# A change to a kernel

A Trainium2 kernel in raw Bass. Each change is traced through the code before it is run; then its result is given, and at the end why.

## The inputs

The reference program's inputs, by name, type and shape:

~~~text
x: float32 [100000, 128]
src: int32 [25000]
dst: int32 [25000]
edge_attr_3: float32 [25000, 3]
L0_gnn_W1: float32 [128, 128]
L0_gnn_att1: float32 [256]
L0_gnn_b1: float32 [128]
L0_gnn_W2: float32 [128, 128]
L0_gnn_att2: float32 [256]
L0_gnn_b2: float32 [128]
L0_gnn_prelu_a: float32 []
L1_gnn_W1: float32 [131, 128]
L1_gnn_b1: float32 [128]
L1_gnn_W2: float32 [128, 128]
L1_gnn_b2: float32 [128]
L1_gnn_gamma: float32 [128]
L1_gnn_beta: float32 [128]
~~~

## The kernel

This version passes the check below. Parts that the changes do not touch are left out, as marked.

~~~python
import concourse.bass as bass
import concourse.mybir as mybir
from contextlib import ExitStack
F32 = mybir.dt.float32
F16 = mybir.dt.float16
I32 = mybir.dt.int32
ALU = mybir.AluOpType
ACT = mybir.ActivationFunctionType
AX = mybir.AxisListType
P = 128
N = 100000
D = 128
# ... lines 13 to 21 left out
W = 132
EPS = 1e-5
# ... lines 24 to 29 left out
G = 7
C = T // G
DP = 125
DG = 10
# ... lines 34 to 51 left out
    def after(self, ins):
        ins.then_inc(self.sem, 1)
        self.eng.wait_ge(self.sem, self.next())
def over_chunks(eng, body, tallies=()):
    turns = C // 2 - 1
    with eng.Fori(0, turns, 1) as i:
        for tally, each in tallies:
            tally.loop(i, 2 * each)
        body(i * 2, 0, False)
        body(i * 2 + 1, 1, False)
    for tally, each in tallies:
        tally.end(turns, 2 * each)
    body(C - 2, 0, False)
    body(C - 1, 1, True)
def turns(eng, n, depth, body, tallies=()):
    warm = depth + depth % 2
    def live(c):
        return [0 <= c - k < n for k in range(depth + 1)]
    for c in range(warm):
        body(c, c // 2, c % 2, live(c))
    pairs = (n - warm) // 2
    with eng.Fori(0, pairs, 1) as i:
        for tally, each in tallies:
            tally.loop(i, 2 * each)
        for slot in range(2):
            body(i * 2 + (warm + slot), i + warm // 2, slot, [True] * (depth + 1))
    for tally, each in tallies:
        tally.end(pairs, 2 * each)
    for c in range(n, n + depth):
        body(c, c // 2, c % 2, live(c))
def wait(eng, sem, value):
    if not isinstance(value, int) or value > 0:
        eng.wait_ge(sem, value)
def squares(nc, fin, rows, less_mean, unused, total):
    for g, place in enumerate(unused):
        ins = nc.scalar.activation(place, rows[:, g, :], ACT.Square, bias=less_mean[:, g:g + 1],
                                   accum_out=total[:, g:g + 1])
    fin.after(ins)
def semaphore(nc, ctx, name):
# ... lines 91 to 107 left out
        big = sb("big", [P, T + 1, W])
        psum = ctx.enter_context(nc.psum_tensor("psum", [P, 8, 512], F32))
        ps = [psum[:, n, :] for n in range(8)]
# ... lines 111 to 115 left out
        before = sb("before", [P, P])
# ... lines 117 to 119 left out
        eps = sb("eps", [P, 1])
        eps_sq = sb("eps_sq", [P, 1])
        beta_mean = sb("beta_mean", [P, 1])
        alpha = sb("alpha", [P, 1])
        drop = sb("drop", [P, 1])
# ... lines 125 to 159 left out
        B = dict(locals())
# ... lines 161 to 175 left out
def setup(nc, B):
    with phase(nc) as ctx:
        def sem(name):
            return semaphore(nc, ctx, name)
        key_i = [ctx.enter_context(nc.sbuf_tensor(f"key_i{n}", [P, T], I32)) for n in range(2)]
        prev_i = ctx.enter_context(nc.sbuf_tensor("prev_i", [P, T], I32))
        wt = [ctx.enter_context(nc.sbuf_tensor(f"wt{n}", [P, P], F32)) for n in range(2)]
        att_bc = [ctx.enter_context(nc.sbuf_tensor(f"att_bc{n}", [P, P], F32)) for n in range(4)]
# ... lines 184 to 190 left out
        weights_up, turned, copied, rows_up, absent_row, stored = (
            sem(n) for n in ("weights_up", "turned", "copied", "rows_up", "absent_row", "stored"))
        pool_own = sem("pool_own")
        block = ctx.enter_context(nc.Block())
        rows_, ps = B["rows_"], B["ps"]
# ... lines 196 to 264 left out
            fin.after(nc.vector.tensor_scalar(B["drop"][:, :], B["alpha"][:, :], -1.0, 1.0, ALU.mult, ALU.add))
# ... lines 266 to 268 left out
            fin.after(nc.vector.scalar_tensor_tensor(out=hid_row[:, 0:D], in0=junk[:, :], scalar=B["drop"][:, 0:1],
                                                     in1=rows_["b1"][:, :], op0=ALU.mult, op1=ALU.add))
# ... lines 271 to 277 left out
        def _(pe):
# ... lines 279 to 284 left out
            for n in range(4):
                last = nc.tensor.matmul(ps[2][:, n * P:n * P + P], att_bc[n][:, :], wt[n // 2][:, :],
# ... lines 287 to 291 left out
def counting(nc, B):
    with phase(nc) as ctx:
        def sb(name, shape, dt=F32):
            return ctx.enter_context(nc.sbuf_tensor(name, shape, dt))
        def sem(name):
            return semaphore(nc, ctx, name)
        ps = B["ps"]
# ... lines 299 to 324 left out
        with phase(nc) as c2:
            made, own, ready, used, summed, ranked, start_up, stored = (
                semaphore(nc, c2, "c_" + n)
# ... lines 328 to 384 left out
            def _(pe):
# ... lines 386 to 390 left out
                with pe.Fori(0, T // 4, 1) as i:
                    for j in range(4):
                        pe.wait_ge(ready, i * 4 + j + 1)
                        for sums, his in acc:
                            last = nc.tensor.matmul(sums, oh_lo[j][:, :], oh_hi[j][:, his], start=False, stop=False)
                        last.then_inc(used, 1)
                for sums, his in acc:
                    last = nc.tensor.matmul(sums, zero16[:, 0:P], zero16[:, 0:his.stop - his.start], start=False, stop=True)
                last.then_inc(summed, 1)
                pe.wait_ge(own, 13)
                nc.tensor.matmul(ps[2][:, 0:1], B["before"][:, :], upto[:, HI - 1:HI], start=True, stop=True)\
                  .then_inc(ranked, 1)
        with phase(nc) as c2:
            def sem2(name):
                return semaphore(nc, c2, name)
            own, diag_up, lo_up, hot_up, lo_hot_up, earlier_up, done = (
# ... lines 407 to 448 left out
            def _(act):
                def digit(t, slot):
                    act.wait_ge(lo_up, t)
                    act.wait_ge(own, 1)
                    nc.scalar.activation(diag[slot][:, :], B["ident16"][:, :], ACT.Copy,
                                         scale=lo["s"][:, bass.ds(t, 1)]).then_inc(diag_up, 1)
                digit(0, 0)
                with act.Fori(0, T // 4, 1) as i:
                    for j in range(4):
# ... lines 458 to 460 left out
                        for sums, his in pieces(B, 0):
                            last = nc.scalar.activation(so_far[j % 2][:, his], sums, ACT.Copy)
# ... lines 463 to 465 left out
            def _(pe):
                acc, at_start, at_count = pieces(B, 0), pieces(B, 2), [pieces(B, bank) for bank in (4, 6)]
                pe.wait_ge(own, 1)
                for sums, his in acc:
                    last = nc.tensor.matmul(sums, zero16[:, 0:P], zero16[:, 0:his.stop - his.start], start=True, stop=True)
# ... lines 471 to 476 left out
                with pe.Fori(0, T // 4, 1) as i:
                    for j in range(4):
# ... lines 479 to 484 left out
                        for sums, his in acc:
                            last = nc.tensor.matmul(sums, oh_lo[j][:, :], oh_hi[j][:, his],
# ... lines 487 to 489 left out
                        for place, his in at_start:
                            nc.tensor.matmul(place, lo_hot16[j][:, :], start_hi16[:, his], start=True, stop=False)
                            last = nc.tensor.matmul(place, lo_hot16[j][:, :], start_lo16[:, his], start=False, stop=True)
                        last.then_inc(start_up, 1)
                        pe.wait_ge(count_taken, t + 1)
                        for place, his in at_count[s]:
                            nc.tensor.matmul(place, lo_hot[j][:, :], so_far[s][:, his], start=True, stop=False)
                            last = nc.tensor.matmul(place, twins[j][:, :], oh_hi[j][:, his], start=False, stop=True)
# ... lines 498 to 548 left out
    fin.after(nc.vector.tensor_tensor(spare[:, :], values, q["new"][:, :], ALU.mult))
# ... lines 550 to 552 left out
    fin.after(nc.vector.scalar_tensor_tensor(out=out[:, :], in0=q["runs"][:, :], scalar=B["ps"][turn][:, 0:1],
                                             in1=out[:, :], op0=ALU.mult, op1=ALU.add))
def propagate_pe(pe, nc, B, o, spare, sent, came, turn):
    pe.wait_ge(sent, turn)
    nc.tensor.matmul(B["ps"][turn][:, 0:1], B["orders"][o]["from_before"][:, :], spare[:, 0:1],
                     start=True, stop=True).then_inc(came, 1)
def order_flags(nc, B, o):
    q, ps = B["orders"][o], B["ps"]
    key = B["dst_key"] if o == "d" else B["s_key"]
    with phase(nc) as ctx:
        def sem(name):
            return semaphore(nc, ctx, name)
# ... lines 565 to 569 left out
        first, last = key[:, 0:1], key[:, T - 1:T]
# ... lines 571 to 578 left out
            fin.after(nc.vector.tensor_tensor(q["new"][:, :], key[:, :], q["prev"][:, :], ALU.not_equal))
# ... lines 580 to 604 left out
    fin.after(nc.vector.scalar_tensor_tensor(out=out, in0=spare, scalar=0.2, in1=spare, op0=ALU.mult, op1=ALU.max))
def running_sums(nc, B, o, scale, name):
    q, big = B["orders"][o], B["big"]
    with phase(nc) as ctx:
        def sem(n):
            return semaphore(nc, ctx, name + n)
        own, act_scaled, pool_scaled, summed, extra_up = (
# ... lines 612 to 652 left out
            nc.tensor.matmul(B["ps"][0][:, 0:W], q["from_later"][:, :], big[:, 0, :], start=True, stop=True)\
              .then_inc(extra_up, 1)
def conv_edges(nc, B, layer):
    q, big, ps = B["orders"]["d"], B["big"], B["ps"]
    ai, aj, top, ex, tmp = B["ai"], B["aj"], B["top"], B["ex"], B["tmp"]
    with phase(nc) as ctx:
        def sem(n):
            return semaphore(nc, ctx, f"e{layer}_" + n)
        if layer == 0:
# ... lines 662 to 667 left out
            def _(sp):
                table = B["x_dst"].rearrange("(p t) d -> p t d", t=T)
                def load(c, slot, last):
                    sp.wait_ge(free, c + 1)
                    sp.dma_start(ring[slot][:, :, :], table[:, bass.ds(c * G, G), :]).then_inc(inn[slot], 16)
                over_chunks(sp, load)
            @block.vector
            def _(dve):
                dve.sem_inc(free, 2)
                dve.sem_inc(ai_up, 1)
                def dots(c, slot, last):
                    dve.wait_ge(ai_up, c + 1)
                    for g in range(G):
                        at = bass.ds(c * G + g, 1)
                        ins = nc.vector.scalar_tensor_tensor(out=junk[0][:, g, :], in0=row(big[:, at, 0:D]), scalar=1.0,
                                                       in1=B["rows_"]["wi1"][:, :], op0=ALU.mult, op1=ALU.mult,
                                                       accum_out=ai[:, at])
# ... lines 685 to 687 left out
                    for g in range(G):
                        at = bass.ds(c * G + g, 1)
                        ins = nc.vector.scalar_tensor_tensor(out=junk[1][:, g, :], in0=ring[slot][:, g, :], scalar=1.0,
                                                             in1=B["rows_"]["wj1"][:, :], op0=ALU.mult, op1=ALU.mult,
                                                             accum_out=aj[:, at])
# ... lines 693 to 726 left out
    with phase(nc) as ctx:
        def sem(n):
            return semaphore(nc, ctx, f"m{layer}_" + n)
        own, cols_up, rows_up, shifted, exp_up = (sem(n) for n in ("own", "cols", "rows", "shifted", "exp"))
        diag = [ctx.enter_context(nc.sbuf_tensor(f"m{layer}_diag{n}", [P, P], F32)) for n in range(2)]
# ... lines 732 to 766 left out
        def _(pe):
            pe.wait_ge(cols_up, 1)
            for n in range(2):
                last = nc.tensor.matmul(ps[n][:, 0:P], B["ones"][:, :], diag[n][:, :], start=True, stop=True)
# ... lines 771 to 776 left out
    with phase(nc) as ctx:
        fixed, stored = (semaphore(nc, ctx, n) for n in (f"w{layer}_fixed", f"w{layer}_stored"))
# ... lines 779 to 794 left out
def by_source(nc, B):
    with phase(nc) as ctx:
        def sem(n):
            return semaphore(nc, ctx, "b_" + n)
# ... lines 799 to 846 left out
def conv_nodes(nc, B, layer):
    q, big, ps, tmp = B["orders"]["s"], B["big"], B["ps"], B["tmp"]
    ai, coef, top, ex = B["ai"], B["coef"], B["top"], B["ex"]
    with phase(nc) as ctx:
        def sem(n):
            return semaphore(nc, ctx, f"n{layer}_" + n)
# ... lines 853 to 877 left out
    with phase(nc) as ctx:
        def sem(n):
            return semaphore(nc, ctx, f"a{layer}_" + n)
# ... lines 881 to 909 left out
def bank_rows(ps, first):
    return [ps[first + g // 4][:, (g % 4) * D:(g % 4) * D + D] for g in range(G)]
# ... lines 912 to 916 left out
def first_rows(nc, B):
    ps, rows_ = B["ps"], B["rows_"]
    with phase(nc) as ctx:
        def sem(n):
            return semaphore(nc, ctx, "h_" + n)
        def sb(n, shape):
            return ctx.enter_context(nc.sbuf_tensor("h_" + n, shape, F32))
        own, fixed, turned, copied, product, biased, active, dotted = (
            sem(n) for n in ("own", "fixed", "turned", "copied", "product", "biased", "active", "dotted"))
        stored = [sem(f"stored{n}") for n in range(2)]
        aj_stored, kept = sem("aj_stored"), sem("kept")
        full = [sb(f"full{n}", [P, G, W]) for n in range(2)]
        flipped = [sb(f"flipped{n}", [P, G * D]) for n in range(2)]
        inverse = [sb(f"inverse{n}", [P, G]) for n in range(2)]
        pre = [sb(f"pre{n}", [P, G, D]) for n in range(2)]
        below = [sb(f"below{n}", [P, G, D]) for n in range(2)]
# ... lines 933 to 937 left out
        def _(dve):
# ... lines 939 to 941 left out
            def body(c, pair, slot, live):
                newest, second, third = live
                other = 1 - slot
# ... lines 945 to 949 left out
                if third:
# ... lines 951 to 967 left out
                    nc.vector.tensor_copy(B["ai2_s"][:, bass.ds(c * G - 2 * G, G)], hid[slot][:, :, D]).then_inc(kept, 1)
# ... lines 969 to 979 left out
        def _(pe):
            def body(c, pair, slot, live):
                if not live[0]:
                    return
                pe.wait_ge(fixed, c + 1)
                for g, o in enumerate(bank_rows(ps, 2 * slot)):
                    ins = nc.tensor.transpose(o, full[slot][:, g, 0:D], B["ident"][:, :])
                ins.then_inc(turned, 1)
                pe.wait_ge(copied, c + 1)
                wait(pe, biased, c - 1)
                for g, o in enumerate(bank_rows(ps, 4 + 2 * slot)):
                    ins = nc.tensor.matmul(o, flipped[slot][:, g * D:g * D + D], B["w1s"][:, :], start=True, stop=True)
                ins.then_inc(product, 1)
            turns(pe, C, 2, body)
        @block.scalar
        def _(act):
            def body(c, pair, slot, live):
                other = 1 - slot
                if live[0]:
                    act.wait_ge(turned, c + 1)
                    wait(act, product, c - 1)
                    nc.scalar.activation(flipped[slot][:, 0:4 * D], ps[2 * slot][:, 0:4 * D], ACT.Copy)
                    nc.scalar.activation(flipped[slot][:, 4 * D:G * D], ps[2 * slot + 1][:, 0:3 * D], ACT.Copy)\
                        .then_inc(copied, 1)
                if live[1]:
                    act.wait_ge(biased, c)
                    nc.scalar.activation(below[other][:, :, :], pre[other][:, :, :], ACT.Relu, scale=-1.0)\
                        .then_inc(active, 1)
            turns(act, C, 2, body)
        @block.sync
        def _(sp):
            table = B["hidden"][0:EP, :].rearrange("(p t) c -> p t c", t=T)
            def body(c, slot, last):
                sp.wait_ge(dotted, c + 1)
                sp.dma_start(table[:, bass.ds(c * G, G), :], hid[slot][:, :, :]).then_inc(stored[slot], 16)
            over_chunks(sp, body)
            sp.dma_start(B["hidden_aj"][0:EP, :].rearrange("(p t) c -> p (t c)", t=T), aj_s[:, :]).then_inc(aj_stored, 16)
            sp.wait_ge(aj_stored, 16)
            for n in range(2):
                sp.wait_ge(stored[n], 16 * (C // 2))
def wide(ap, g):
    return ap.rearrange("p (a d) -> p a d", a=1).to_broadcast([ap.shape[0], g, D])
class BareRows:
    def __init__(self, nc, ctx, B, name):
        self.nc, self.B, self.n = nc, B, BARE_CHUNKS[name]
        order = list(BARE_CHUNKS)
        assert sum(BARE_CHUNKS.values()) == DC and self.n % 2 == 0
        self.first = sum(BARE_CHUNKS[k] for k in order[:order.index(name)])
        def sem(n):
            return semaphore(nc, ctx, f"z{name}_" + n)
        def sb(n, shape):
            return ctx.enter_context(nc.sbuf_tensor(f"z{name}_" + n, shape, F32))
        self.own, self.act_own, self.x_free, self.below_up, self.clipped, self.mean_up, self.var_up = (
            sem(n) for n in ("own", "act_own", "x_free", "below_up", "clipped", "mean_up", "var_up"))
        self.roots_up, self.roots_turned, self.roots_row, self.factor_up, self.u_up, self.u_var_up, self.done, self.spread_up = (
            sem(n) for n in ("roots_up", "roots_turned", "roots_row", "factor_up", "u_up", "u_var_up", "done", "spread_up"))
        self.x_in, self.stored = ([sem(f"{n}{k}") for k in range(2)] for n in ("x_in", "stored"))
        self.x, self.v, self.result = ([sb(f"{n}{k}", [DP, DG, D]) for k in range(2)] for n in ("x", "v", "result"))
        self.below = sb("below", [DP, DG, D])
        self.factor, self.unused = ([B["ps"][first + g // 4][0:DP, (g % 4) * D:(g % 4) * D + D] for g in range(DG)]
                                    for first in (0, 3))
        self.mean = [sb(f"mean{k}", [DP, DG]) for k in range(2)]
        self.sum, self.squares, self.u_sum, self.u_mean, self.u_squares, self.u_dev, self.u_inv = (
            sb(n, [DP, DG]) for n in ("sum", "squares", "u_sum", "u_mean", "u_squares", "u_dev", "u_inv"))
        self.dev, self.inv = sb("dev", [DP, 2, DG]), sb("inv", [DP, 4, 32])
        self.spread, self.inv_row = sb("spread", [P, DG, D]), sb("inv_row", [P, DP])
    def vector(self, dve):
        v, B = self.nc.vector, self.B
        fin = Finished(dve, self.own)
        b2, beta = B["rows_"]["b2"][0:DP, :], B["rows_"]["beta"][0:DP, :]
        v.memset(self.inv[:, :, :], 0.0)
        v.memset(self.spread[64:P, :, :], 0.0)
        for g in range(DG):
            v.tensor_scalar(self.spread[0:32, g, :], B["ones"][0:32, :], B["ident"][0:32, g:g + 1], None, ALU.mult)
            ins = v.tensor_scalar(self.spread[32:64, g, :], B["rows_"]["gamma"][32:64, :], B["ident"][32:64, 32 + g:33 + g],
                                  None, ALU.mult)
# ... lines 1056 to 1145 stand in the diff
            flat = table[self.first * rows:(self.first + self.n) * rows, :].rearrange("(c p g) d -> c p g d", p=DP, g=DG)
            return flat[bass.ds(c, 1), :, :, :].rearrange("c p g d -> (c p) g d")
        def load(c, slot):
            sp.dma_start(self.x[slot][:, :, :], at(self.B["x"], c)).then_inc(self.x_in[slot], 16)
        def store(c, slot):
            sp.wait_ge(self.done, c + 1)
            sp.dma_start(at(self.B["out"], c), self.result[slot][:, :, :]).then_inc(self.stored[slot], 16)
        load(0, 0)
        load(1, 1)
        with sp.Fori(0, self.n // 2 - 1, 1) as i:
            for slot in range(2):
                sp.wait_ge(self.x_free, i * 2 + slot + 1)
                load(i * 2 + slot + 2, slot)
                store(i * 2 + slot, slot)
        for slot in range(2):
            store(self.n - 2 + slot, slot)
        for slot in range(2):
            sp.wait_ge(self.stored[slot], 16 * (self.n // 2))
def second_rows(nc, B):
    ps, rows_ = B["ps"], B["rows_"]
    with phase(nc) as ctx:
        def sem(n):
            return semaphore(nc, ctx, "g_" + n)
        def sb(n, shape):
            return ctx.enter_context(nc.sbuf_tensor("g_" + n, shape, F32))
        own, act_own, fixed, turned, copied, product, biased, added, clipped, mean_up, var_up, roots_up = (
            sem(n) for n in ("own", "act_own", "fixed", "turned", "copied", "product", "biased", "added", "clipped",
                             "mean_up", "var_up", "roots_up"))
        y_up, y_turned, y_copied, y_product, m_up, factor_up, u_up, u_var_up, done, z_free = (
            sem(n) for n in ("y_up", "y_turned", "y_copied", "y_product", "m_up", "factor_up", "u_up", "u_var_up",
                             "done", "z_free"))
        y_stored, m_stored = [sem(f"y_stored{k}") for k in range(2)], sem("m_stored")
        x_in = [sem(f"x_in{n}") for n in range(G)]
        attr_zero, attr_cleared, attr_in = sem("attr_zero"), sem("attr_cleared"), sem("attr_in")
        scattered = [sem(f"sc{n}") for n in range(G)]
        full = [sb(f"full{n}", [P, G, 130]) for n in range(2)]
        flipped, y_flipped, ms = (sb(n, [P, G * D]) for n in ("flipped", "y_flipped", "m"))
        xs, v, ys, result = ([sb(f"{k}{n}", [P, G, D]) for n in range(2)] for k in ("x", "v", "y", "result"))
        pre, factor = sb("pre", [P, G, D]), sb("factor", [P, G, D])
        mean = [sb(f"mean{n}", [P, G]) for n in range(2)]
        inverse, total, sq, u_total, u_mean, u_sq, u_dev, u_inv = (
            sb(n, [P, G]) for n in ("inverse", "total", "sq", "u_total", "u_mean", "u_sq", "u_dev", "u_inv"))
        dev, inv = sb("dev", [P, 2, G]), sb("inv", [P, 2, G])
        block = ctx.enter_context(nc.Block())
        @block.vector
        def _(dve):
            fin, vec = Finished(dve, own), nc.vector
            vec.memset(B["edge_w"][:, :], 0.0)
            vec.memset(B["attr"][:, :, :], 0.0).then_inc(attr_zero, 1)
            dve.wait_ge(attr_zero, 1)
            vec.memset(B["attr"][:, :, 3], 1.0).then_inc(attr_cleared, 1)
            def body(c, pair, slot, live):
                newest, second, third, oldest = live
                other = 1 - slot
                if third:
                    dve.wait_ge(var_up, c - 1)
                if second:
                    dve.wait_ge(fixed, c)
                    fin.after(vec.reciprocal(inverse[:, :], full[other][:, :, 129]))
                    dve.wait_ge(product, c)
                    for g, o in enumerate(bank_rows(ps, 2)):
                        ins = vec.scalar_tensor_tensor(out=pre[:, g, :], in0=o, scalar=inverse[:, g:g + 1],
                                                       in1=rows_["b2"][:, :], op0=ALU.mult, op1=ALU.add)
# ... lines 1209 to 1212 left out
                    vec.tensor_tensor(pre[:, :, :], pre[:, :, :], xs[other][:, :, :], ALU.add).then_inc(added, 1)
                    dve.wait_ge(added, c * 2 - 1)
                    vec.tensor_tensor(v[other][:, :, :], pre[:, :, :], xs[other][:, :, :], ALU.add).then_inc(added, 1)
                if third:
                    fin.after(vec.reciprocal(inv[:, :, :], dev[:, :, :]))
                    dve.sem_inc(roots_up, 1)
                    wait(dve, y_stored[slot], (pair - 1) * 16)
                    wait(dve, y_turned, c - 2)
# ... lines 1221 to 1224 left out
                if newest:
                    wait(dve, turned, c - 1)
# ... lines 1227 to 1229 left out
                if oldest:
                    dve.wait_ge(u_var_up, c - 2)
# ... lines 1232 to 1235 left out
                    ins.then_inc(done, 1)
                if second:
                    dve.wait_ge(clipped, c)
                    dve.wait_ge(added, c * 2)
                    for g in range(G):
                        ins = vec.scalar_tensor_tensor(out=v[other][:, g, :], in0=pre[:, g, :], scalar=B["drop"][:, 0:1],
                                                       in1=v[other][:, g, :], op0=ALU.mult, op1=ALU.add,
                                                       accum_out=total[:, g:g + 1])
                    fin.after(ins)
                    vec.tensor_scalar(mean[other][:, :], total[:, :], -1.0 / D, None, ALU.mult).then_inc(mean_up, 1)
                    dve.wait_ge(mean_up, c)
                if third:
                    dve.wait_ge(factor_up, c - 1)
                    wait(dve, z_free, c - 3)
                    if oldest:
                        dve.wait_ge(done, c - 2)
# ... lines 1252 to 1257 left out
                    vec.tensor_scalar(u_mean[:, :], u_total[:, :], -1.0 / D, B["beta_mean"][:, 0:1], ALU.mult,
                                      ALU.subtract).then_inc(u_up, 1)
# ... lines 1260 to 1262 left out
            def body(c, pair, slot, live):
                newest, second, third, oldest = live
                if third:
                    pe.wait_ge(y_up, c - 1)
                    wait(pe, y_copied, c - 2)
                    for g, o in enumerate(bank_rows(ps, 4)):
                        ins = nc.tensor.transpose(o, ys[slot][:, g, :], B["ident"][:, :])
                    ins.then_inc(y_turned, 1)
                if newest:
                    pe.wait_ge(fixed, c + 1)
                    wait(pe, copied, c)
                    for g, o in enumerate(bank_rows(ps, 0)):
                        ins = nc.tensor.transpose(o, full[slot][:, g, 0:D], B["ident"][:, :])
                    ins.then_inc(turned, 1)
                    pe.wait_ge(copied, c + 1)
                    wait(pe, biased, c)
                    for g, o in enumerate(bank_rows(ps, 2)):
                        ins = nc.tensor.matmul(o, flipped[:, g * D:g * D + D], B["w2s"][:, :], start=True, stop=True)
                    ins.then_inc(product, 1)
                if third:
                    pe.wait_ge(y_copied, c - 1)
                    wait(pe, m_up, c - 2)
                    for g, o in enumerate(bank_rows(ps, 6)):
                        ins = nc.tensor.matmul(o, y_flipped[:, g * D:g * D + D], B["m1s"][:, :], start=True, stop=True)
                    ins.then_inc(y_product, 1)
# ... lines 1288 to 1292 left out
        def _(act):
            fin = Finished(act, act_own)
            def body(c, pair, slot, live):
                newest, second, third, oldest = live
                if second:
                    act.wait_ge(added, c * 2)
                    nc.scalar.activation(pre[:, :, :], pre[:, :, :], ACT.Relu, scale=-1.0).then_inc(clipped, 1)
                if third:
                    act.wait_ge(roots_up, c - 1)
                    for g in range(G):
                        ins = nc.scalar.activation(factor[:, g, :], rows_["gamma"][:, :], ACT.Identity,
                                                   bias=inv[:, 0, g:g + 1], scale=inv[:, 1, g:g + 1])
                    ins.then_inc(factor_up, 1)
                    act.wait_ge(y_turned, c - 1)
                    wait(act, y_product, c - 2)
                    copy_flipped(y_flipped, 4, y_copied)
                if newest:
                    act.wait_ge(turned, c + 1)
                    wait(act, product, c)
                    copy_flipped(flipped, 0, copied)
                if second:
                    act.wait_ge(mean_up, c)
                    squares(nc, fin, v[1 - slot], mean[1 - slot], [pre[:, g, :] for g in range(G)], sq)
                    nc.scalar.activation(dev[:, 0, :], sq[:, :], ACT.Sqrt, bias=B["eps"][:, 0:1], scale=1.0 / D)
                    nc.scalar.activation(dev[:, 1, :], sq[:, :], ACT.Sqrt, bias=B["eps_sq"][:, 0:1],
                                         scale=(1.0 + EPS) / D).then_inc(var_up, 1)
                if third:
                    act.wait_ge(u_up, c - 1)
                    squares(nc, fin, result[slot], u_mean, [factor[:, g, :] for g in range(G)], u_sq)
                    nc.scalar.activation(u_dev[:, :], u_sq[:, :], ACT.Sqrt, bias=B["eps"][:, 0:1], scale=1.0 / D)\
                        .then_inc(u_var_up, 1)
                    act.wait_ge(y_product, c - 1)
                    wait(act, m_stored, (c - 2) * 16)
                    copy_flipped(ms, 6, m_up)
# ... lines 1327 to 1340 left out
            def body(c, slot, last):
                sp.wait_ge(y_up, c + 1)
                sp.dma_start(at(B["mixed"][0:EP, :], c), ys[slot][:, :, :]).then_inc(y_stored[slot], 16)
                sp.wait_ge(m_up, c + 1)
                sp.dma_start(at(B["mixed_m"][0:EP, :], c), ms[:, :].rearrange("p (g d) -> p g d", d=D)).then_inc(m_stored, 16)
# ... lines 1346 to 1379 left out
def edge_network(nc, B):
    ps, rows_, big = B["ps"], B["rows_"], B["big"]
    with phase(nc) as ctx:
        def sem(n):
            return semaphore(nc, ctx, "u_" + n)
        def sb(n, shape):
            return ctx.enter_context(nc.sbuf_tensor("u_" + n, shape, F32))
        own, act_own, cleared, sliced, turned, copied, product, summed = (
            sem(n) for n in ("own", "act_own", "cleared", "sliced", "turned", "copied", "product", "summed"))
        big_in = [sem(f"big{n}") for n in range(G)]
        attr = B["attr"]
        piece = [sb(f"piece{n}", [P, 4 * G]) for n in range(2)]
        below_up, clipped, mean_up, var_up, y_up, x_free = (
            sem(n) for n in ("below_up", "clipped", "mean_up", "var_up", "y_up", "x_free"))
        x_in, y_stored = ([sem(f"{k}{n}") for n in range(2)] for k in ("x_in", "y_stored"))
        xs, ys = ([sb(f"{k}{n}", [P, G, D]) for n in range(2)] for k in ("x", "y"))
        below = sb("below", [P, G, D])
        mean, total, sq, dev, inv = (sb(n, [P, G]) for n in ("mean", "total", "sq", "dev", "inv"))
        flipped = [sb(f"flipped{n}", [4 * G, P]) for n in range(2)]
        block = ctx.enter_context(nc.Block())
        @block.gpsimd
        def _(gp):
            gp.wait_ge(cleared, 1)
# ... lines 1403 to 1409 left out
        def _(sp):
            table = B["x_dst"].rearrange("(p t) d -> p t d", t=T)
            def rows_of(c, pair, slot, live):
                new, _, old = live
                if new:
                    wait(sp, x_free, c - 1)
                    sp.dma_start(xs[slot][:, :, :], table[:, bass.ds(c * G, G), :]).then_inc(x_in[slot], 16)
                if old:
                    sp.wait_ge(y_up, c - 1)
                    sp.dma_start(table[:, bass.ds(c * G - 2 * G, G), :], ys[slot][:, :, :]).then_inc(y_stored[slot], 16)
            turns(sp, C, 2, rows_of)
            for n in range(2):
                sp.wait_ge(y_stored[n], 16 * (C // 2))
        @block.vector
        def _(dve):
            fin = Finished(dve, own)
            dve.sem_inc(turned, 1)
            nc.vector.memset(big[:, 0:T, 129], 1.0).then_inc(cleared, 1)
            nc.vector.tensor_copy(piece[0][:, :], attr[:, 0:G, :].rearrange("p g k -> p (g k)")).then_inc(sliced, 1)
            dve.wait_ge(sliced, 1)
            def result_row(c, slot):
                dve.wait_ge(var_up, c + 1)
                fin.after(nc.vector.reciprocal(inv[:, :], dev[:, :]))
                for g in range(G):
                    ins = nc.vector.tensor_scalar(ys[slot][:, g, :], ys[slot][:, g, :], mean[:, g:g + 1], inv[:, g:g + 1],
# ... lines 1435 to 1437 left out
            def body(c, pair, slot, live):
                new, old = live
                if new:
                    if not (isinstance(c, int) and c == 0):
                        dve.wait_ge(turned, c)
                        nc.vector.tensor_copy(piece[slot][:, :].rearrange("p (g k) -> p g k", k=4),
                                              attr[:, bass.ds(c * G, G), :]).then_inc(sliced, 1)
                    wait(dve, y_stored[slot], pair * 16)
                    dve.wait_ge(x_in[slot], pair * 16 + 16)
                    nc.vector.tensor_tensor(below[:, :, :], xs[slot][:, :, :], wide(rows_["b2"][:, :], G), ALU.add)\
                      .then_inc(below_up, 1)
                    nc.vector.scalar_tensor_tensor(out=ys[slot][:, :, :], in0=xs[slot][:, :, :], scalar=2.0,
                                                   in1=wide(rows_["b2"][:, :], G), op0=ALU.mult, op1=ALU.add).then_inc(x_free, 1)
                if old:
                    result_row(c - 1, 1 - slot)
                if new:
                    dve.wait_ge(clipped, c + 1)
                    dve.wait_ge(x_free, c + 1)
                    for g in range(G):
                        ins = nc.vector.scalar_tensor_tensor(out=ys[slot][:, g, :], in0=below[:, g, :],
                                                             scalar=B["drop"][:, 0:1], in1=ys[slot][:, g, :],
                                                             op0=ALU.mult, op1=ALU.add, accum_out=total[:, g:g + 1])
                    fin.after(ins)
                    nc.vector.tensor_scalar(mean[:, :], total[:, :], -1.0 / D, None, ALU.mult).then_inc(mean_up, 1)
                    dve.wait_ge(mean_up, c + 1)
                    dve.wait_ge(product, c + 1)
                    for n in range(G):
                        dve.wait_ge(big_in[n], c * 16 + 16)
                    for first, n in ((0, 4), (4, 3)):
                        rows = big[:, bass.ds(c * G + first, n), 0:D]
                        ins = nc.vector.tensor_tensor(
                            rows, ps[2 + 2 * slot + first // 4][:, 0:n * D].rearrange("p (g d) -> p g d", d=D), rows, ALU.add)
                    ins.then_inc(summed, 1)
            turns(dve, C, 1, body, [(fin, 2)])
        @block.tensor
        def _(pe):
            def body(c, slot, last):
                pe.wait_ge(sliced, c + 1)
                nc.tensor.transpose(ps[slot][0:4 * G, 0:P], piece[slot][:, :], B["ident"][:, :]).then_inc(turned, 1)
                pe.wait_ge(copied, c + 1)
                for n, wd in ((0, 4 * D), (1, 3 * D)):
                    ins = nc.tensor.matmul(ps[2 + 2 * slot + n][:, 0:wd], flipped[slot][:, :],
                                           B["edge_w"][:, n * 4 * D:n * 4 * D + wd], start=True, stop=True)
                ins.then_inc(product, 1)
            over_chunks(pe, body)
# ... lines 1483 to 1501 stand in the diff
            return semaphore(nc, ctx, "v_" + n)
        def sb(n, shape):
            return ctx.enter_context(nc.sbuf_tensor("v_" + n, shape, F32))
        own, act_own, fixed, turned, copied, product, counted, mean_up, var_up, roots_up, factor_up, u_up, u_var_up = (
            sem(n) for n in ("own", "act_own", "fixed", "turned", "copied", "product", "counted", "mean_up", "var_up",
                             "roots_up", "factor_up", "u_up", "u_var_up"))
        done, y_free, z_free, alone_in, alone_free = (
            sem(n) for n in ("done", "y_free", "z_free", "alone_in", "alone_free"))
        y_in = [sem(f"y_in{n}") for n in range(G)]
        scattered = [sem(f"sc{n}") for n in range(G)]
        full = [sb(f"full{n}", [P, G, 130]) for n in range(2)]
        flipped, alone = sb("flipped", [P, G * D]), sb("alone", [P, G, D])
        ys, y_beta, z, result = ([sb(f"{k}{n}", [P, G, D]) for n in range(2)] for k in ("y", "y_beta", "z", "result"))
        mean = [sb(f"mean{n}", [P, G]) for n in range(2)]
        total, sq, dev, inv, u_total, u_mean, u_sq, u_dev, u_inv = (
            sb(n, [P, G]) for n in ("total", "sq", "dev", "inv", "u_total", "u_mean", "u_sq", "u_dev", "u_inv"))
        factor, unused = bank_rows(ps, 4), bank_rows(ps, 6)
        block = ctx.enter_context(nc.Block())
        @block.vector
        def _(dve):
            fin, vec = Finished(dve, own), nc.vector
            fin.after(vec.tensor_scalar(B["absent"][:, :], B["dst_start"][:, :], float(ABSENT), None, ALU.is_equal))
            def body(c, pair, slot, live):
                newest, second, third, oldest = live
                other = 1 - slot
                if third:
                    dve.wait_ge(var_up, c - 1)
                    vec.reciprocal(inv[:, :], dev[:, :]).then_inc(roots_up, 1)
                if second:
                    dve.wait_ge(fixed, c)
                    dve.wait_ge(product, c)
                    for g, o in enumerate(bank_rows(ps, 2)):
                        ins = vec.scalar_tensor_tensor(out=z[other][:, g, :], in0=rows_["mb2"][:, :],
                                                       scalar=full[other][:, g, 129:130], in1=o, op0=ALU.mult, op1=ALU.add)
# ... lines 1536 to 1539 left out
                    for g in range(G):
                        ins = vec.scalar_tensor_tensor(out=ys[other][:, g, :], in0=alone[:, g, :],
                                                       scalar=B["absent"][:, bass.ds(c * G + (g - G), 1)],
                                                       in1=ys[other][:, g, :], op0=ALU.mult, op1=ALU.add)
                    fin.after(ins)
                    dve.sem_inc(alone_free, 1)
                    vec.tensor_tensor(y_beta[other][:, :, :], ys[other][:, :, :], wide(rows_["beta"][:, :], G), ALU.add)
                    for g in range(G):
                        ins = vec.scalar_tensor_tensor(out=z[other][:, g, :], in0=z[other][:, g, :], scalar=1.0,
                                                       in1=ys[other][:, g, :], op0=ALU.mult, op1=ALU.add,
                                                       accum_out=total[:, g:g + 1])
                    fin.after(ins)
                    dve.sem_inc(y_free, 1)
                    vec.tensor_scalar(mean[other][:, :], total[:, :], -1.0 / D, None, ALU.mult).then_inc(mean_up, 1)
                    dve.wait_ge(mean_up, c)
                if newest:
                    wait(dve, turned, c - 1)
# ... lines 1557 to 1559 left out
                if oldest:
                    dve.wait_ge(u_var_up, c - 2)
# ... lines 1562 to 1565 left out
                    ins.then_inc(done, 1)
                if third:
                    dve.wait_ge(factor_up, c - 1)
                    wait(dve, z_free, c - 3)
# ... lines 1570 to 1574 left out
                    for g in range(G):
                        ins = vec.scalar_tensor_tensor(out=result[slot][:, g, :], in0=result[slot][:, g, :], scalar=1.0,
                                                       in1=y_beta[slot][:, g, :], op0=ALU.mult, op1=ALU.add,
                                                       accum_out=u_total[:, g:g + 1])
                    fin.after(ins)
                    if oldest:
                        dve.wait_ge(done, c - 2)
                    vec.tensor_scalar(u_mean[:, :], u_total[:, :], -1.0 / D, None, ALU.mult).then_inc(u_up, 1)
            turns(dve, C, 3, body, [(fin, 5)])
        @block.tensor
        def _(pe):
            def body(c, slot, last):
                pe.wait_ge(fixed, c + 1)
                for g, o in enumerate(bank_rows(ps, 0)):
                    ins = nc.tensor.transpose(o, full[slot][:, g, 0:D], B["ident"][:, :])
                ins.then_inc(turned, 1)
                pe.wait_ge(copied, c + 1)
                pe.wait_ge(counted, c)
                for g, o in enumerate(bank_rows(ps, 2)):
                    ins = nc.tensor.matmul(o, flipped[:, g * D:g * D + D], B["m2s"][:, :], start=True, stop=True)
                ins.then_inc(product, 1)
# ... lines 1596 to 1599 left out
            def body(c, pair, slot, live):
                newest, second, third, oldest = live
                if third:
                    act.wait_ge(roots_up, c - 1)
                    for g in range(G):
                        ins = nc.scalar.activation(factor[g], rows_["gamma"][:, :], ACT.Copy, scale=inv[:, g:g + 1])
                    ins.then_inc(factor_up, 1)
                if second:
                    act.wait_ge(mean_up, c)
                    squares(nc, fin, z[1 - slot], mean[1 - slot], unused, sq)
                    nc.scalar.activation(dev[:, :], sq[:, :], ACT.Sqrt, bias=B["eps"][:, 0:1], scale=1.0 / D)\
                        .then_inc(var_up, 1)
                if newest:
                    act.wait_ge(turned, c + 1)
                    wait(act, product, c)
                    nc.scalar.activation(flipped[:, 0:4 * D], ps[0][:, 0:4 * D], ACT.Copy)
                    nc.scalar.activation(flipped[:, 4 * D:G * D], ps[1][:, 0:3 * D], ACT.Copy).then_inc(copied, 1)
                if third:
                    act.wait_ge(u_up, c - 1)
                    squares(nc, fin, result[slot], u_mean, unused, u_sq)
                    nc.scalar.activation(u_dev[:, :], u_sq[:, :], ACT.Sqrt, bias=B["eps"][:, 0:1], scale=1.0 / D)\
                        .then_inc(u_var_up, 1)
            turns(act, C, 3, body, [(fin, 2)])
        @block.sync
        def _(sp):
            table = B["x_dst"].rearrange("(p t) d -> p t d", t=T)
            def load(c):
                sp.dma_start(alone[:, :, :], table[:, bass.ds(c * G, G), :]).then_inc(alone_in, 16)
# ... lines 1628 to 1668 left out
~~~

## The check

Each version is built for the chip and then run in the instruction-level simulator with its race detector on. The run must end, and the outputs must be finite and agree with the reference within bounds. A version can fail by a data race, a semaphore race, a deadlock, NaN or inf, wrong values, a read of memory that it has not written, or a refusal by the build. The simulator fills memory that was never written with NaN and refuses most reads of bytes that still belong to an earlier tile. The race detector takes semaphore waits and drains, with what follows from them, as order. Queue order serves between TensorE's matmuls and transposes, except in the row-tile case below; on another engine it does not order a compute instruction's write after an earlier compute instruction's read, whatever the distance. It also counts as data races, when nothing orders them, two engines on one PSUM bank and 32-partition quadrant, reads included; two matmuls from different row tiles of one tiling mode into one bank and quadrant; and two Pool instructions in which different Q7 cores both read or both write the same 16 partitions, the cores being counted from each operand's start partition. A wait on an engine's compute instruction covers its earlier compute instructions. Most reads of SBUF or PSUM bytes last written under another tensor's name are refused, padding included.

## Change 1, to the kernel above

~~~diff
--- before.py
+++ after.py
@@ -1056,90 +1056,92 @@
         ins.then_inc(self.spread_up, 1)
         dve.wait_ge(self.spread_up, 1)
         def body(c, pair, slot, live):
-            new, middle, old = live
-            this, last = self.v[slot], self.v[1 - slot]
+            ahead, new, middle, old = live
+            other = 1 - slot
+            if new:
+                v.scalar_tensor_tensor(out=self.v[other][:, :, :], in0=self.x[other][:, :, :], scalar=2.0, in1=wide(b2, DG),
+                                       op0=ALU.mult, op1=ALU.add).then_inc(self.x_free, 1)
             if middle:
-                dve.wait_ge(self.var_up, c)
+                dve.wait_ge(self.var_up, c - 1)
+                v.reciprocal(self.inv[:, 0:2, 0:DG], self.dev[:, :, :]).then_inc(self.roots_up, 1)
             if new:
+                dve.wait_ge(self.clipped, c)
+                dve.wait_ge(self.x_free, c)
+                for g in range(DG):
+                    ins = v.scalar_tensor_tensor(out=self.v[other][:, g, :], in0=self.below[:, g, :],
+                                                 scalar=B["drop"][0:DP, 0:1], in1=self.v[other][:, g, :],
+                                                 op0=ALU.mult, op1=ALU.add, accum_out=self.sum[:, g:g + 1])
+                fin.after(ins)
+                v.tensor_scalar(self.mean[other][:, :], self.sum[:, :], -1.0 / D, None, ALU.mult).then_inc(self.mean_up, 1)
+                dve.wait_ge(self.mean_up, c)
+            if ahead:
                 dve.wait_ge(self.x_in[slot], pair * 16 + 16)
                 v.tensor_tensor(self.below[:, :, :], self.x[slot][:, :, :], wide(b2, DG), ALU.add).then_inc(self.below_up, 1)
-                v.scalar_tensor_tensor(out=this[:, :, :], in0=self.x[slot][:, :, :], scalar=2.0, in1=wide(b2, DG),
-                                       op0=ALU.mult, op1=ALU.add).then_inc(self.x_free, 1)
-            if middle:
-                v.reciprocal(self.inv[:, 0:2, 0:DG], self.dev[:, :, :]).then_inc(self.roots_up, 1)
             if old:
-                dve.wait_ge(self.u_var_up, c - 1)
+                dve.wait_ge(self.u_var_up, c - 2)
                 fin.after(v.reciprocal(self.u_inv[:, :], self.u_dev[:, :]))
+                result = self.result[other]
                 for g in range(DG):
-                    ins = v.tensor_scalar(self.result[slot][:, g, :], self.result[slot][:, g, :], self.u_mean[:, g:g + 1],
+                    ins = v.tensor_scalar(result[:, g, :], result[:, g, :], self.u_mean[:, g:g + 1],
                                           self.u_inv[:, g:g + 1], ALU.add, ALU.mult)
                 ins.then_inc(self.done, 1)
-            if new:
-                dve.wait_ge(self.clipped, c + 1)
-                dve.wait_ge(self.x_free, c + 1)
+            if middle:
+                dve.wait_ge(self.factor_up, c - 1)
+                if old:
+                    dve.wait_ge(self.done, c - 2)
+                wait(dve, self.stored[slot], (pair - 1) * 16)
+                u = self.result[slot]
                 for g in range(DG):
-                    ins = v.scalar_tensor_tensor(out=this[:, g, :], in0=self.below[:, g, :], scalar=B["drop"][0:DP, 0:1],
-                                                 in1=this[:, g, :], op0=ALU.mult, op1=ALU.add,
-                                                 accum_out=self.sum[:, g:g + 1])
-                fin.after(ins)
-                v.tensor_scalar(self.mean[slot][:, :], self.sum[:, :], -1.0 / D, None, ALU.mult).then_inc(self.mean_up, 1)
-                dve.wait_ge(self.mean_up, c + 1)
-            if middle:
-                dve.wait_ge(self.factor_up, c)
-                if old:
-                    dve.wait_ge(self.done, c - 1)
-                wait(dve, self.stored[1 - slot], (pair + slot - 1) * 16)
-                u = self.result[1 - slot]
-                for g in range(DG):
-                    ins = v.scalar_tensor_tensor(out=u[:, g, :], in0=last[:, g, :], scalar=self.mean[1 - slot][:, g:g + 1],
+                    ins = v.scalar_tensor_tensor(out=u[:, g, :], in0=self.v[slot][:, g, :], scalar=self.mean[slot][:, g:g + 1],
                                                  in1=self.factor[g], op0=ALU.add, op1=ALU.mult,
                                                  accum_out=self.u_sum[:, g:g + 1])
                 fin.after(ins)
                 v.tensor_tensor(u[:, :, :], u[:, :, :], wide(beta, DG), ALU.add)
                 v.tensor_scalar(self.u_mean[:, :], self.u_sum[:, :], -1.0 / D, B["beta_mean"][0:DP, 0:1], ALU.mult,
                                 ALU.subtract).then_inc(self.u_up, 1)
-        turns(dve, self.n, 2, body, [(fin, 3)])
+        turns(dve, self.n, 3, body, [(fin, 3)])
     def scalar(self, act):
         a, B = self.nc.scalar, self.B
         fin = Finished(act, self.act_own)
         eps, eps_sq = B["eps"][0:DP, 0:1], B["eps_sq"][0:DP, 0:1]
         def body(c, pair, slot, live):
-            new, middle, old = live
+            ahead, new, middle, old = live
+            other = 1 - slot
+            if middle:
+                act.wait_ge(self.roots_turned, c - 1)
+                a.activation(self.inv_row[:, :], B["ps"][6][:, 0:DP], ACT.Copy).then_inc(self.roots_row, 1)
             if new:
+                act.wait_ge(self.mean_up, c)
+                squares(self.nc, fin, self.v[other], self.mean[other], self.unused, self.squares)
+                a.activation(self.dev[:, 0, :], self.squares[:, :], ACT.Sqrt, bias=eps, scale=1.0 / D)
+                a.activation(self.dev[:, 1, :], self.squares[:, :], ACT.Sqrt, bias=eps_sq, scale=(1.0 + EPS) / D)\
+                    .then_inc(self.var_up, 1)
+                act.wait_ge(self.var_up, c)
+            if ahead:
                 act.wait_ge(self.below_up, c + 1)
                 a.activation(self.below[:, :, :], self.below[:, :, :], ACT.Relu, scale=-1.0).then_inc(self.clipped, 1)
             if middle:
-                act.wait_ge(self.roots_turned, c)
-                a.activation(self.inv_row[:, :], B["ps"][6][:, 0:DP], ACT.Copy).then_inc(self.roots_row, 1)
-            if new:
-                act.wait_ge(self.mean_up, c + 1)
-                squares(self.nc, fin, self.v[slot], self.mean[slot], self.unused, self.squares)
-                a.activation(self.dev[:, 0, :], self.squares[:, :], ACT.Sqrt, bias=eps, scale=1.0 / D)
-                a.activation(self.dev[:, 1, :], self.squares[:, :], ACT.Sqrt, bias=eps_sq, scale=(1.0 + EPS) / D)\
-                    .then_inc(self.var_up, 1)
-                act.wait_ge(self.var_up, c + 1)
-            if middle:
-                act.wait_ge(self.u_up, c)
-                squares(self.nc, fin, self.result[1 - slot], self.u_mean, self.unused, self.u_squares)
+                act.wait_ge(self.u_up, c - 1)
+                squares(self.nc, fin, self.result[slot], self.u_mean, self.unused, self.u_squares)
                 a.activation(self.u_dev[:, :], self.u_squares[:, :], ACT.Sqrt, bias=eps, scale=1.0 / D)\
                     .then_inc(self.u_var_up, 1)
-        turns(act, self.n, 2, body, [(fin, 2)])
+        turns(act, self.n, 3, body, [(fin, 2)])
     def tensor(self, pe):
         t, ps = self.nc.tensor, self.B["ps"]
         pe.wait_ge(self.spread_up, 1)
         def body(c, pair, slot, live):
-            if not live[1]:
+            if not live[2]:
                 return
-            pe.wait_ge(self.roots_up, c)
+            pe.wait_ge(self.roots_up, c - 1)
             t.transpose(ps[6][:, 0:DP], self.inv[:, :, :].rearrange("p k g -> p (k g)"), self.B["ident"][0:DP, 0:DP])\
              .then_inc(self.roots_turned, 1)
-            pe.wait_ge(self.roots_row, c)
+            pe.wait_ge(self.roots_row, c - 1)
             for bank in range(3):
                 first, last = bank * 4, min(bank * 4 + 4, DG)
                 ins = t.matmul(ps[bank][0:DP, 0:(last - first) * D], self.inv_row[:, :],
                                self.spread[:, first:last, :].rearrange("p g d -> p (g d)"), start=True, stop=True)
             ins.then_inc(self.factor_up, 1)
-        turns(pe, self.n, 2, body)
+        turns(pe, self.n, 3, body)
     def sync(self, sp):
         rows = DP * DG
         def at(table, c):
@@ -1483,19 +1485,24 @@
         @block.scalar
         def _(act):
             fin = Finished(act, act_own)
-            def body(c, slot, last):
-                act.wait_ge(turned, c + 2)
-                nc.scalar.activation(flipped[slot][:, :], ps[slot][0:4 * G, 0:P], ACT.Copy).then_inc(copied, 1)
-                act.wait_ge(below_up, c + 1)
-                nc.scalar.activation(below[:, :, :], below[:, :, :], ACT.Relu, scale=-1.0).then_inc(clipped, 1)
-                act.wait_ge(mean_up, c + 1)
-                act.wait_ge(cleared, 1)
-                squares(nc, fin, ys[slot], mean, bank_rows(ps, 6), sq)
-                nc.scalar.activation(dev[:, :], sq[:, :], ACT.Sqrt, bias=B["eps"][:, 0:1], scale=1.0 / D).then_inc(var_up, 1)
-                act.wait_ge(summed, c + 1)
-                rows = big[:, bass.ds(c * G, G), 0:D]
-                nc.scalar.activation(rows, rows, ACT.Gelu)
-            over_chunks(act, body, [(fin, 1)])
+            def body(c, pair, slot, live):
+                new, last = live
+                if new:
+                    act.wait_ge(turned, c + 2)
+                    nc.scalar.activation(flipped[slot][:, :], ps[slot][0:4 * G, 0:P], ACT.Copy).then_inc(copied, 1)
+                    act.wait_ge(below_up, c + 1)
+                    nc.scalar.activation(below[:, :, :], below[:, :, :], ACT.Relu, scale=-1.0).then_inc(clipped, 1)
+                if last:
+                    act.wait_ge(summed, c)
+                    act.wait_ge(cleared, 1)
+                    rows = big[:, bass.ds(c * G - G, G), 0:D]
+                    nc.scalar.activation(rows, rows, ACT.Gelu)
+                if new:
+                    act.wait_ge(mean_up, c + 1)
+                    act.wait_ge(cleared, 1)
+                    squares(nc, fin, ys[slot], mean, bank_rows(ps, 6), sq)
+                    nc.scalar.activation(dev[:, :], sq[:, :], ACT.Sqrt, bias=B["eps"][:, 0:1], scale=1.0 / D).then_inc(var_up, 1)
+            turns(act, C, 1, body, [(fin, 1)])
     running_sums(nc, B, "d", None, "su_")
     with phase(nc) as ctx:
         def sem(n):
~~~

### Trace

1. Hunks in order.
 - `vector`: pipeline depth goes from 2 to 3. The 2x+b2 write of `v`, the drop step and the mean move one trip after the `below` write. Touches `x`, `v`, `below`, `sum`, `mean`, `inv`, `result`, `u_*` and semaphores `x_free`, `clipped`, `mean_up`, `var_up`, `factor_up`, `done`, `stored`, `u_var_up`.
 - `scalar`: same depth. The `inv_row` copy and the squares come first, then Relu of the next chunk. Touches banks 3 to 6, `dev`, `squares`, `u_squares`.
 - `tensor`: acts on `live[2]`, with waits shifted by one. Banks 0 to 2 and 6.
 - `edge_network` scalar block: `over_chunks` becomes `turns` of depth 1, and the Gelu of chunk c-1 moves into trip c. Touches `big`, `summed`, `cleared`, `flipped`, `sq`, `dev`.
 - `BareRows.sync` appears only as trailing context; its body is unchanged.

2. `turns` with depth 3. `warm = depth + depth % 2` gives 4. Trips 0 to 3 are unrolled, the loop covers trips 4 to n-1 (pair = i+2 = c//2), and the tail is trips n to n+2. In trip c, `ahead` is chunk c, `new` is c-1, `middle` is c-2 and `old` is c-3. Chunks c and c-2 use `slot`; c-1 and c-3 use `other`. The vector body in steady state has three `fin.after` calls (new, old, middle), matching `(fin, 3)`; scalar has two `squares`, matching `(fin, 2)`. The tallies agree.

3. `below` is a single buffer. Can chunk c overwrite it while chunk c-1 is being read? Trip c reads it after `dve.wait_ge(self.clipped, c)`, and Relu of chunk c-1 makes `clipped` equal c. `fin.after(ins)` waits for the reads before `ahead` writes. This closes. Act then waits `below_up` at c+1, the count for chunk c.

4. `v[other]` is rewritten at the head of trip c, over chunk c-3. Vector read that chunk in `middle` of trip c-1, followed by `fin.after(ins)`. Act's squares on it precede `var_up` c-2, which Vector waited on in trip c-1. After the write, `dve.wait_ge(self.x_free, c)` orders the read-modify step. It closes. `mean[other]` has the same readers and the same waits. `sum` is free because `mean_up` c-1 was waited on in trip c-1.

5. `inv`, `dev` and the banks.
 - `reciprocal` into `inv` for chunk c-2 follows `factor_up` c-2, waited on in trip c-1. That count comes from PE matmuls issued after the transpose that read `inv`.
 - Act rewrites `dev` in trip c only after `mean_up` c, which Vector issues after that reciprocal.
 - PE rewrites banks 0 to 2 after `roots_up` c-1. Vector issues it after the `fin.after` that closed its reading of `factor` for chunk c-3.
 - Bank 6 is rewritten after `roots_row` c-2 for the previous chunk. `inv_row` is rewritten after `roots_turned` c-1, a transpose later on PE than the matmuls that read it.

 No open pair here.

6. `result`, `u_mean` and `u_squares`. `wait(dve, self.stored[slot], (pair - 1) * 16)`: in trip 4, pair is 2, so 16, the store of chunk 0 in slot 0. In trip 5 it is 16 on slot 1, chunk 1. Correct. `u_mean` is rewritten after `done` c-2, chunk c-3. `u_squares` is rewritten after `u_up` c-1, which follows Vector's wait on `u_var_up` c-2. These close.

7. Do the compute engines wait on each other in a ring? Vector trip c needs `var_up` c-1 and `u_var_up` c-2, both from Act trip c-1, and `clipped` c, also from Act trip c-1. Act trip c needs `roots_turned` c-1, from the reciprocal near the head of Vector trip c by way of PE, then `mean_up` c, `below_up` c+1 and `u_up` c-1, in the order Vector produces them. No ring among these three.

8. Does the unchanged `sync` still feed them? Its queue is `load(0, 0)`, `load(1, 1)`, then for i = 0:
 - slot 0: wait `x_free` >= 1, `load(2, 0)`, then `store(0, 0)`, whose first line is `sp.wait_ge(self.done, c + 1)`, that is `done` >= 1;
 - slot 1: wait `x_free` >= 2, `load(3, 1)`, then `store(1, 1)`.

 So the load of chunk 3 is issued only after `done` reaches 1.

9. Vector by hand.
 - Trip 0: `x_in[0]` >= 16, `below` for chunk 0.
 - Trip 1: `x_free` becomes 1, drop step for chunk 0, then `x_in[1]` >= 16.
 - Trip 2: `x_free` becomes 2, reciprocal for chunk 0, drop step for chunk 1, `ahead` waits `x_in[0]` >= 32. Chunk 2 was loaded after `x_free` >= 1, so this passes. `old` is false (2-3 < 0), so `done` stays 0. `middle` produces `u_up` 1.
 - Trip 3: `x_free` becomes 3, reciprocal for chunk 1, drop step for chunk 2, then `ahead`: `dve.wait_ge(self.x_in[slot], pair * 16 + 16)` with slot 1 and pair 1, so `x_in[1]` >= 32. That needs `load(3, 1)`.

 The first `ins.then_inc(self.done, 1)`, for chunk 0, stands below this line, in `if old:` of trip 3.

10. Does that close a cycle? Sync cannot issue `load(3, 1)` before `done` >= 1; Vector cannot reach the increment of `done` before `x_in[1]` >= 32. Neither can move. `done` is incremented only in that block, and `x_in[1]` only by `load` into slot 1: chunk 1 gives 16 and the next 16 is chunk 3. At the old depth, `done` for chunk 0 came in trip 2, whose input chunk 2 was loaded before `store(0)`, so no cycle stood there. The Trainium skill's page on debugging hangs lists an unsatisfiable set of semaphore waits as a usual cause at kernel level.

11. Could n be too small for chunk 3 to exist? `assert sum(BARE_CHUNKS.values()) == DC and self.n % 2 == 0` keeps n even. One chunk is DP*DG = 1250 rows, and N = 100000 rows would make 80 chunks, if DC covers all rows; its line is left out. Only n = 2 for every name would escape, and then `turns` would have `pairs` = -1 and its warm and tail trips would overlap. So some name has n >= 4 and meets trip 3 with `ahead` true.

12. `edge_network`, briefly. `warm` is 2 and the tail is trip C. Act trip c waits `summed` >= c, from Vector trip c-1, before the Gelu of chunk c-1. Vector trip c then needs `clipped` c+1, issued by Act before that Gelu, and `var_up` c from Act trip c-1. `dev` and `sq` are rewritten after `mean_up` c+1, which follows Vector's `result_row(c - 1, ...)` and its wait on `var_up` c. Nothing circular and no open race.

13. Weighing. The buffer reuse traced in steps 3 to 6 is ordered, and the edge hunk holds. The cycle of steps 8 to 10 depends on no timing: the third pipeline step pushes `done` for chunk 0 behind the wait for chunk 3, while sync still stores chunk 0 before loading chunk 3. The forecast is a hang in `BareRows`, with sync on `done` >= 1 and Vector on `x_in[1]` >= 32.

Verdict before the run: it deadlocks (chance of passing: 3 in 100).

### Result

The version deadlocked.

~~~text
DeadlockException: Deadlock detected!
simulate(): machine quiescent with 43 timeline(s) still parked — deadlock:
  core 0 I-21203: parked on SemWait { wait: SyncWait { sync_type: semaphore, id: 121, ant_name: Some("zb_done"), wait_mode: sem_ge_reg, wait_value: None, wait_reg: Some("SP_tmp_5717") }, receive_overhead_ns: 0 }
  core 0 I-4383: parked on SemWait { wait: SyncWait { sync_type: semaphore, id: 124, ant_name: Some("zb_x_in1"), wait_mode: sem_ge_imm, wait_value: Some(32), wait_reg: None }, receive_overhead_ns: 7 }
  core 0 I-5502: parked on SemWait { wait: SyncWait { sync_type: semaphore, id: 111, ant_name: Some("zb_below_up"), wait_mode: sem_ge_imm, wait_value: Some(4), wait_reg: None }, receive_overhead_ns: 8 }
[cut]
~~~

## Trying a fix

Steps 8 to 10 found it: I-4383 is Vector on `zb_x_in1` >= 32, I-21203 sync on `zb_done` (value in a register), I-5502 Act on `zb_below_up` >= 4; the message is cut. Sync must issue `load(c + 3)` before `store(c)`; this keeps the new Vector order.

~~~diff
--- before.py
+++ after.py
@@ -1155,11 +1155,15 @@
         load(0, 0)
         load(1, 1)
-        with sp.Fori(0, self.n // 2 - 1, 1) as i:
+        sp.wait_ge(self.x_free, 1)
+        load(2, 0)
+        with sp.Fori(0, self.n // 2 - 2, 1) as i:
             for slot in range(2):
-                sp.wait_ge(self.x_free, i * 2 + slot + 1)
-                load(i * 2 + slot + 2, slot)
+                sp.wait_ge(self.x_free, i * 2 + slot + 2)
+                load(i * 2 + slot + 3, 1 - slot)
                 store(i * 2 + slot, slot)
-        for slot in range(2):
-            store(self.n - 2 + slot, slot)
+        sp.wait_ge(self.x_free, self.n - 2)
+        load(self.n - 1, 1)
+        for c in range(self.n - 4, self.n):
+            store(c, c % 2)
         for slot in range(2):
             sp.wait_ge(self.stored[slot], 16 * (self.n // 2))
~~~

Chunk 3 is now loaded after `x_free` >= 2, before the first wait on `done`. In general `load(c)` follows `store(c - 4)`, whose `done` comes in Vector trip c-1. The loop loads chunks 3 to n-2, and the tail loads n-1 and stores the last four. The peeling needs n >= 6 for its loop to have a trip, as `turns` at depth 3 already does. The main risk is a race in later trips that the hang hid; the traced orders make that unlikely. Chance of passing: 88 in 100.

The patched version passed the check.

The run confirms that the patch cures the hang and that the rest of the change passes (not run on a chip). It gives up no part of the change. The loads of chunks 0 to 3 now stand before the first wait on `done`, where only those of chunks 0 to 2 stood; the deeper pipeline needs the fourth. The patch needs n >= 6 in every instance of `BareRows` for its loop to have a trip; the chunk counts stand in left-out lines, and the pass agrees with that. "Sync must issue" in the try is too strong: Vector could instead run `if old:` above `if ahead:`, which no run tested. The edge hunk was not run alone.

## Why change 1 failed

The deciding rule comes from the code: one queue waits in order for a count whose producer waits on a later load. The old depth was safe because `load(c + 2)` stood before `store(c)` and Vector finished chunk c in trip c+2; the new depth finishes it in trip c+3, after that trip's input wait. A chip would hang too (not run); the Trainium skill's page on debugging hangs names unsatisfiable semaphore waits as a cause.

The trace in hindsight. The forecast was right, and steps 8 to 10 decided it: they named both waits before the run. Step 11 rested on left-out lines for DC and the chunk counts; the parked wait on `zb_x_in1` settles that at least one instance reaches trip 3 with `ahead` true. The lines of steps 3 to 6 and the edge hunk of step 12 stand unchanged in the patched version, whose pass agrees with their closing.

To carry over. When a change puts a pipeline's wait for a later input before the end of an earlier output, and one in-order queue both loads and stores, replay that queue for the first trips: each load must be issued before any store wait on that queue whose increment comes only after that load's consumer.
